# A change to a kernel

A Trainium2 kernel in raw Bass. Each change is traced through the code before it is run; then its result is given, and at the end why.

## The inputs

From the reference program:

~~~python
kernel_name = 'mk_macaron_d2_jaxref_r8_84f7f8'
~~~

The reference program's inputs, by name, type and shape:

~~~text
L0_attn_x: float32 [2, 1024, 128]
L0_attn_Wq: float32 [128, 128]
L0_attn_Wk: float32 [128, 128]
L0_attn_Wv: float32 [128, 128]
L0_attn_Wo: float32 [128, 128]
L0_attn_Wg: float32 [16, 128]
L0_attn_bg: float32 [16]
L0_ffn_Wr: float32 [128, 8]
L0_ffn_br: float32 [8]
L0_ffn_W1: float32 [8, 128, 128]
L0_ffn_b1: float32 [8, 128]
L0_ffn_W2: float32 [8, 128, 128]
L0_ffn_b2: float32 [8, 128]
L1_attn_Wq: float32 [128, 128]
L1_attn_bq: float32 [128]
L1_attn_Wk: float32 [128, 128]
L1_attn_bk: float32 [128]
L1_attn_Wv: float32 [128, 128]
L1_attn_bv: float32 [128]
L1_attn_gamma: float32 [128]
L1_attn_beta: float32 [128]
L1_ffn_Wr: float32 [128, 8]
L1_ffn_W1: float32 [8, 128, 512]
L1_ffn_b1: float32 [8, 512]
L1_ffn_W2: float32 [8, 512, 128]
L1_ffn_b2: float32 [8, 128]
~~~

## The kernel

This version passes the check below. Parts that the changes do not touch are left out, as marked.

~~~python
from contextlib import ExitStack
import concourse.bass as bass
from concourse import mybir
ALU = mybir.AluOpType
ACT = mybir.ActivationFunctionType
AX = mybir.AxisListType
F32 = mybir.dt.float32
BF16 = mybir.dt.bfloat16
U32 = mybir.dt.uint32
I32 = mybir.dt.int32
P = 128
B, S = 2, 1024
N = B * S
T = N // P
TB = S // P
E = 8
CAP = N // E
F1 = 512
FB = F1 // P
NT = T + E - 1
H, DH = 16, 8
# ... lines 22 to 25 left out
WB = F1 + FB * P + FB
# ... lines 27 to 44 left out
HALVES = ((0, T // 2), (T // 2, T))
PARTS = (HALVES, HALVES, HALVES, ((0, T),))
ZSTEPS = [GR // 2 * NS + Z0 + n for n in range(16)] + [3 * GR // 4 * NS + Z0 + n for n in range(9)]
ROOTS = {4: (0, 8, 2), 13: (0, 8, 4), 18: (8, 12, 5), 23: (8, 12, 6)}
COLS = {}
def _columns():
    at = 0
    for name, width in (
        ("ident", P), ("tri", P), ("r8", P), ("r16", P), ("e256", P), ("jt", P), ("ti", NT * 2 * E), ("ids", T + 1),
        ("f0_wr", E), ("f0_br", E), ("f0_b1", E), ("f1_wr", E), ("a0_bg", 1), ("a1_bq", 1), ("a1_bk", 1),
        ("f0_w1", E * P), ("f0_w2", E * P), ("f0_b2", E * P),
        ("a0_wq", P), ("a0_wk", P), ("a0_wg", P), ("a0_wv", DH * P), ("a0_wo", P), ("hsum", 2 * 32),
        ("a1_wq", P), ("a1_wk", P), ("a1_wv", P), ("a1_bv", P), ("a1_gamma", P), ("a1_beta", P),
# ... lines 58 to 64 left out
def part_number(k, p):
    return sum(len(x) for x in PARTS[:k]) + p + 1
# ... lines 67 to 84 left out
def attention_plan():
    turns = attention_turns()
    plan, at, held = [], 0, []
# ... lines 88 to 119 left out
def macaron_kernel(nc, x_in, params, f1_pack, f1_b2, out):
    with ExitStack() as ctx:
        def sb(name, shape, dt=F32):
            return ctx.enter_context(nc.sbuf_tensor(name, shape, dt))
        def sem(name):
            return ctx.enter_context(nc.semaphore(name))
        X = sb("X", [P, T, P])
        XN = sb("XN", [P, T, P + 1])
        XNT = sb("XNT", [P, N])
        C = sb("C", [P, NCOL])
        TRI = sb("TRI", [P, P], BF16)
        ONES = sb("ONES", [P, P], BF16)
# ... lines 132 to 136 left out
        FILL = sb("FILL", [P, P + 1])
# ... lines 138 to 150 left out
        PRD = sb("PRD", [P, E, T])
# ... lines 152 to 171 left out
        SCATI = sb("SCATI", [P, T], U32)
        GATHI = sb("GATHI", [P, T], U32)
        ARENA = sb("ARENA", [P, 32768])
        class Carve:
            def __init__(self):
                self.at = 0
            def __call__(self, *shape):
                size = 1
                for s in shape:
                    size *= s
                a = ARENA[:, self.at:self.at + size]
                self.at += size
                assert self.at <= 32768
                return a
            def bf(self, size):
                a = ARENA[:, self.at:self.at + size // 2].bitcast(BF16)
                self.at += size // 2
                assert self.at <= 32768
                return a
        WEIGHTS = 32768 - E * WB
        WT = ARENA[:, WEIGHTS:WEIGHTS + E * WB]
        m = Carve()
        XG = m(T * P).rearrange("p (t d) -> p t d", t=T)
        YG = m(T * P).rearrange("p (t d) -> p t d", t=T)
        XS = m(NT * (P + 1)).rearrange("p (t d) -> p t d", t=NT)
        XST = m(NT * P)
        EO = m(NT * P).rearrange("p (t d) -> p t d", t=NT)
        HB = m(2 * F1).rearrange("p (r f) -> p r f", r=2)
        HG = m(2 * F1).rearrange("p (r f) -> p r f", r=2)
# ... lines 201 to 206 stand in the diff
        RL = m(2 * 512).rearrange("p (r n) -> p r n", r=2)
        EXQ = m(2 * 512).rearrange("p (r n) -> p r n", r=2)
        ST = m(2 * S).rearrange("p (r n) -> p r n", r=2)
        QS = m(8 * S).rearrange("p (r n) -> p r n", r=8)
        Y = m(2 * S).rearrange("p (b n) -> p b n", b=2)
        m = Carve()
        Q3 = m.bf(Q3R * 4 * S).rearrange("p (r g n) -> p r g n", r=Q3R, g=4)
        K3 = m.bf(Q3R * 4 * S).rearrange("p (r g n) -> p r g n", r=Q3R, g=4)
        SPLIT = m.at
        PT = m(NPT * 512).rearrange("p (r n) -> p r n", r=NPT)
        MD = m(NPT * P).rearrange("p (r n) -> p r n", r=NPT)
        ZT = m(2 * S).rearrange("p (r n) -> p r n", r=2)
        m.at = max(m.at, SPLIT + 7 * 512 + 2 * 3 * N // 2)
        V9 = m(T * H * 9).rearrange("p (t h j) -> p t h j", t=T, h=H)
        BQS = m(1)
# ... lines 222 to 229 left out
        assert m.at <= WEIGHTS
        sp0 = ARENA[:, SPLIT:SPLIT + 7 * 512 + 2 * 3 * N // 2]
        QF = sp0[:, 0:4 * 512].rearrange("p (r n) -> p r n", r=4)
        RF = sp0[:, 4 * 512:7 * 512].rearrange("p (r n) -> p r n", r=3)
# ... lines 234 to 242 stand in the diff
        def col(name, k=None, n=None):
            at, width = COLS[name]
            if k is None:
                return C[:, at:at + width]
            return C[:, at + k:at + k + n]
# ... lines 248 to 250 left out
        rest_loaded = sem("rest_loaded")
        consts_made = sem("consts_made")
        fill_made = sem("fill_made")
# ... lines 254 to 259 stand in the diff
        pool_step = sem("pool_step")
        act_step = sem("act_step")
        var_ready = sem("var_ready")
# ... lines 263 to 270 left out
        lg_ready = sem("lg_ready")
        ex_ready = sem("ex_ready")
        mask_ready = sem("mask_ready")
        counts_done = sem("counts_done")
        index_ready = sem("index_ready")
        gath_ready = sem("gath_ready")
# ... lines 277 to 283 stand in the diff
        hid_biased = sem("hid_biased")
# ... lines 285 to 291 stand in the diff
        x_updated = sem("x_updated")
        g_done = sem("g_done")
        g_ready = sem("g_ready")
# ... lines 295 to 329 left out
        z_copied = sem("z_copied")
        z_turned = sem("z_turned")
        z_scaled = sem("z_scaled")
# ... lines 333 to 344 stand in the diff
        def feature_parts(n):
            if n < 4:
                return RL[:, n % 2, :], EXQ[:, n % 2, :]
            return (RL, EXQ)[n // 6][:, n % 2, :], PS[:, n, :]
        def before(k, per0, per1):
            return min(k, 2) * per0 + max(k - 2, 0) * per1
# ... lines 351 to 353 left out
        score_number = {x: n for n, x in enumerate(scores)}
# ... lines 355 to 366 left out
        for n, x in enumerate(plan):
# ... lines 368 to 370 left out
            elif x[0] in "BM":
                banks = (4, 5, 6) if n < last_tile else (0, 1, 2, 3, 4, 5, 6)
                bank = min(banks, key=lambda b: users.get(b, (-1, None))[0])
# ... lines 374 to 384 left out
        def head_number(hh):
            G, g = divmod(hh, 4)
# ... lines 387 to 389 left out
        def _(sp):
            for a in range(0, T, 4):
                sp.dma_start(X[:, a:a + 4, :], x_rows[:, a:a + 4, :]).then_inc(x_loaded[a // 4], 16)
# ... lines 393 to 400 stand in the diff
                sp.wait_ge(x_updated, T)
                for e in range(E):
# ... lines 403 to 417 stand in the diff
            def soft():
                def store_part(b, w, a):
                    half = slice(b * S, (b + 1) * S)
                    for place in ((a,), (a, a + 3))[w and a < 2]:
                        sp.dma_start((qd, kd)[w][:, place, :, half], PART[:, w, a, half]
# ... lines 423 to 426 left out
                def load_q(G):
                    b, ring = G // NG, G % Q3R
                    q = qd[heads_of(G), :, :, b * S:(b + 1) * S].rearrange("g a d n -> (a d) g n")
                    sp.wait_ge(parts_stored[b][0], 3 * 16)
                    for c in range(3):
                        sp.dma_start(Q3[3 * DH * c:3 * DH * (c + 1), ring, :, :], q).then_inc(ring_loaded[ring], 16)
                def load_k(G):
                    b, ring = G // NG, G % Q3R
                    sp.wait_ge(parts_stored[b][1], 5 * 16)
                    for c in range(3):
                        k = kd[heads_of(G), c:c + 3, :, b * S:(b + 1) * S].rearrange("g a d n -> (a d) g n")
                        sp.dma_start(K3[3 * DH * c:3 * DH * (c + 1), ring, :, :], k).then_inc(ring_loaded[ring], 16)
                for w in range(2):
                    sp.wait_ge(part0_done, 2 * (w + 1))
                    store_part(0, w, 0)
                    sp.wait_ge(part1_done, 2 * (w + 1))
                    store_part(0, w, 1)
                    sp.wait_ge(part2_done, 2 * (w + 1))
# ... lines 445 to 447 left out
                sp.wait_ge(ring_loaded[0], 6 * 16)
                for r in range(3):
                    sp.dma_start(K3[MR + r:MR + r + 1, :, :, :].rearrange("o r g n -> o (r g n)"),
                                 ONES[0:Q3R * 4 * S // P, :]).then_inc(ones_loaded, 16)
                for w in range(2):
                    sp.wait_ge(late_parts, 2 * (w + 1))
# ... lines 454 to 458 left out
                for x in plan:
                    if x[0] == "M":
# ... lines 461 to 463 left out
                        sp.wait_ge(m_copied, maxima_number[hh, h] + 1)
                        sp.dma_start(Q3[MR:MR + 3, G % Q3R, g, tiles[0] * P:(tiles[-1] + 1) * P],
                                     MT[0:3 * len(tiles), hh % 4, :]).then_inc(m_rows[hh % 4], 16)
                    if x[0] == "V" and x[1] % NS == NS - 1:
                        G = x[1] // NS
                        if G + Q3R < GR:
                            sp.wait_ge(pv_done, NS * (G + 1))
# ... lines 471 to 479 left out
            for t in range(0, T, 4):
                sp.wait_ge(x_updated, T * 3 + t + 4)
                sp.dma_start(out_rows[:, t:t + 4, :], X[:, t:t + 4, :]).then_inc(out_stored, 16)
            sp.wait_ge(out_stored, 16 * T // 4)
        @block.tensor
        def _(pe):
            ident = col("ident")
            def norm_turned(ln, kind, k):
                wr = col("f0_wr" if kind == "ffn0" else "f1_wr")
                def logits(c):
                    pe.wait_ge(xt_copied, 4 * ln + c + 1)
                    bank = 2 if k == 3 or c < 2 else 4
                    for t in range(4 * c, 4 * c + 4):
                        i = nc.tensor.matmul(PS[:, bank, t * E:(t + 1) * E], XNT[:, t * P:(t + 1) * P], wr,
                                             start=True, stop=True)
                    return i
                def gates(c):
                    pe.wait_ge(rest_loaded, 16)
                    pe.wait_ge(xt_copied, 4 * ln + c + 1)
                    nc.tensor.matmul(PS[:, 4 + c, :], col("a0_wg"), XNT[:, c * 512:(c + 1) * 512],
                                     start=True, stop=True).then_inc(g_done, 1)
                def turn(c):
                    pe.wait_ge(xn_ready, T * ln + 4 * c + 4)
                    if 4 * ln + c >= 2:
                        pe.wait_ge(xt_copied, 4 * ln + c - 1)
                    for t in range(4 * c, 4 * c + 4):
                        i = nc.tensor.transpose(PS[:, c % 2, (t % 4) * P:(t % 4 + 1) * P], XN[:, t, 0:P], ident)
                    i.then_inc(xt_turned, 1)
                if ln == 5:
# ... lines 509 to 516 left out
                    logits(3).then_inc(logits_done, 1)
                    counts(k, 0)
                elif kind in ("ffn0", "ffn1"):
# ... lines 520 to 522 left out
                    logits(1).then_inc(logits_done, 1)
# ... lines 524 to 532 left out
                    logits(3).then_inc(logits_done, 1)
                    counts(k, 1)
                else:
                    for c in range(T // 4):
                        turn(c)
# ... lines 538 to 540 left out
                        gates(T // 4 - 1)
            def counts(k, p):
                a, b = PARTS[k][p]
                mask = MASKB[:, a * E:b * E]
                at, width = 2 * a * E, (b - a) * E
                pe.wait_ge(mask_ready, part_number(k, p))
                nc.tensor.matmul(PS[:, 3 + 2 * p, at:at + width], TRI[:, :], mask, start=True, stop=True)
                nc.tensor.matmul(PS[:, 3 + 2 * p, at + width:at + 2 * width], ONES[:, :], mask, start=True,
                                 stop=True).then_inc(counts_done, 1)
            def moe(kind, ln, k):
                chunks = chunks_of(kind)
# ... lines 552 to 591 stand in the diff
                owner = {}
                def up1(i):
                    n = (k - 2) * NT + i
                    owner[i] = pe.value_load(OWNERI[0:1, i:i + 1], min_val=0, max_val=E - 1)
                    pe.wait_ge(xs_copied, nb + i // 4 + 1)
# ... lines 597 to 603 left out
                    ins.then_inc(hid_done, 1)
                def down1(i):
                    pe.wait_ge(hid_active, base + i + 1)
                    if i >= 2:
                        pe.wait_ge(eo_copied, base + i - 1)
# ... lines 609 to 613 left out
                    ins.then_inc(eo_done, 1)
# ... lines 615 to 623 left out
            def linear(ln):
                pe.wait_ge(xt_copied, 4 * ln + 4)
                pe.wait_ge(rest_loaded, 16)
                def features(n):
# ... lines 628 to 630 left out
                    bank = (2, 3, 0, 1, 4, 5, 6, 7)[n]
                    nc.tensor.matmul(PS[:, bank, :], col(("a0_wk", "a0_wq")[w]),
                                     XNT[:, c * 512:(c + 1) * 512], start=True, stop=True).then_inc(qk_done, 1)
# ... lines 634 to 686 left out
            def soft(ln):
                pe.wait_ge(xt_copied, 4 * ln + 4)
                for n in range(8):
# ... lines 690 to 692 left out
                    nc.tensor.matmul(PS[:, n % 4, :], col(("a1_wq", "a1_wk")[w]),
                                     XNT[:, c * 512:(c + 1) * 512], start=True, stop=True).then_inc(proj_done, 1)
# ... lines 695 to 721 left out
                for x in plan:
# ... lines 723 to 727 left out
                    elif kind in "BM":
                        bank = bank_of[x]
# ... lines 730 to 740 left out
                    elif kind == "M":
                        pe.wait_ge(m_split, maxima_number[k, i] + 1)
                        at, width = unit_columns(i)
                        o = PS[0:width, bank, 0:P // 2].bitcast(BF16)
                        nc.tensor.transpose(o, M3[:, k % 4, at:at + width], IDB[:, :]).then_inc(m_turned, 1)
                    elif kind == "T":
                        pe.wait_ge(z_copied, 4 * (k + 1))
                        for c in range(8 * i, 8 * i + 8):
                            src = ZT[:, :, :].rearrange("p a (r c) -> p c a r", c=16)[:, c]
# ... lines 750 to 763 left out
                    elif kind == "V":
# ... lines 765 to 778 left out
                        for lo, hi, what in parts:
                            if what == "masked":
                                pe.wait_ge(b_masked, masked_before(k + 1))
                            for g in range(4):
                                b, h = head_number(4 * G + g)
                                r = (4 * k + g) % NPT
                                v, width = V9[:, b * TB + j, h, :], 9
                                probs = PT[:, r, lo:hi]
                                if what == "denominator":
                                    v, width = ONE8, 32
                                elif what == "masked":
                                    v, width, probs = v[:, 0:DH], DH, MD[:, r, :]
# ... lines 791 to 805 left out
        def _(act):
# ... lines 807 to 809 left out
            def std(c):
# ... lines 811 to 813 left out
                nc.scalar.activation(RSTD[:, 4 * c:4 * c + 4], MV[:, 4 * c:4 * c + 4, 1], ACT.Sqrt,
                                     bias=EPS1[:, :]).then_inc(std_ready, 1)
            def copy_y(b):
                for c in range(2):
                    act.wait_ge(sums_done, 2 * (b + 1) + (c if b == B - 1 else 0))
                    nc.scalar.copy(Y[:, b, c * 512:(c + 1) * 512], PS[:, 4 + 2 * b + c, :]).then_inc(y_copied, 1)
            def norm_turned(ln, after_soft):
# ... lines 821 to 823 left out
                for c in range(T // 4):
# ... lines 825 to 833 left out
                    nc.scalar.copy(XNT[:, c * 512:(c + 1) * 512], PS[:, c % 2, :]).then_inc(xt_copied, 1)
            def moe(kind, k):
                if kind == "ffn0":
                    for p, (a, b) in enumerate(PARTS[k]):
                        act.wait_ge(lg_ready, part_number(k, p))
                        nc.scalar.activation(EX[:, a:b, :], LG[:, a:b, :], ACT.Exp).then_inc(ex_ready, 1)
                else:
                    act.wait_ge(lg_ready, part_number(k, len(PARTS[k]) - 1))
                    nc.scalar.activation(EX[:, :, :], LG[:, :, :], ACT.Exp).then_inc(ex_ready, 1)
                chunks = chunks_of(kind)
                nb = before(k, len(chunks_of("ffn0")), len(chunks_of("ffn1")))
# ... lines 845 to 863 stand in the diff
                def copy_w1(i):
                    owner = act.value_load(OWNERI[0:1, i:i + 1], min_val=0, max_val=E - 1)
                    if i >= 2:
                        act.wait_ge(hid_done, base + i - 1)
                    nc.scalar.copy(W1[:, i % 2, :], WT[:, bass.ds(owner * WB, F1)]).then_inc(w1_copied, 1)
                copy_w1(0)
                for i in range(NT):
                    if i + 1 < NT:
                        copy_w1(i + 1)
                    if i % 4 == 0 and i // 4 + 2 < len(chunks):
                        copy_turned(i // 4 + 2)
                    act.wait_ge(hid_biased, (k - 2) * NT + i + 1)
                    if i >= 2:
                        act.wait_ge(eo_done, base + i - 1)
                    nc.scalar.activation(HG[:, i % 2, :], HB[:, i % 2, :], ACT.Gelu).then_inc(hid_active, 1)
            def linear():
                for c in range(4):
                    act.wait_ge(g_done, c + 1)
                    nc.scalar.activation(GT[:, c * 512:(c + 1) * 512], PS[:, 4 + c, :], ACT.Sigmoid,
                                         bias=col("a0_bg")).then_inc(g_ready, 1)
                for n in range(8):
# ... lines 885 to 889 left out
                    bank = (2, 3, 0, 1, 4, 5, 6, 7)[n]
                    relu, power = feature_parts(n)
                    nc.scalar.activation(relu, PS[:, bank, :], ACT.Relu, scale=scale).then_inc(relu_done, 1)
                    if n >= 4:
                        act.wait_ge(relu_done, n + 1)
                    nc.scalar.activation(power, PS[:, bank, :], ACT.Exp, scale=scale).then_inc(exq_done, 1)
                copy_y(0)
            def soft():
                act.wait_ge(v9_ones, 1)
                nc.scalar.activation(BQS[:, :], col("a1_bq"), ACT.Copy, scale=S ** -0.5).then_inc(act_step, 1)
                act.wait_ge(act_step, 1)
                for n in range(8):
# ... lines 902 to 906 left out
                    nc.scalar.activation(QF[:, n % 4, :], PS[:, n % 4, :], ACT.Identity,
                                         bias=(BQS[:, :], col("a1_bk"))[w], scale=(S ** -0.5, 1.0)[w]).then_inc(qf_done, 1)
                    act.wait_ge(qf_done, n + 1)
                    nc.scalar.copy(PART[:, w, 0, four], QF[:, n % 4, :]).then_inc(part0_done, 1)
                for x in plan:
                    kind, k, i = x
                    if kind == "M":
                        act.wait_ge(m_turned, maxima_number[k, i] + 1)
                        before = rows_stored(k, i) - 16
                        if before:
                            act.wait_ge(m_rows[k % 4], before)
                        width = unit_columns(i)[1]
# ... lines 919 to 933 left out
                    elif kind == "V" and k % NS in (TB - 1, NS - 1):
# ... lines 935 to 938 left out
                        nc.scalar.copy(ZT[:, G % 2, half * 512:(half + 1) * 512], PS[:, 7, :]).then_inc(z_copied, 1)
# ... lines 940 to 949 left out
        def _(dve):
# ... lines 951 to 994 left out
            def constants():
                dve.wait_ge(early_loaded, 16)
                nc.vector.tensor_copy(TRI[:, :], col("tri")).then_inc(consts_made, 1)
                nc.vector.tensor_copy(IDB[:, :], col("ident")).then_inc(consts_made, 1)
                nc.vector.memset(ONES[:, :], 1.0).then_inc(consts_made, 1)
                ids = col("ids")
                nc.vector.tensor_copy(FILL[:, P:P + 1].bitcast(U32), ids[:, T:T + 1]).then_inc(fill_made, 1)
# ... lines 1002 to 1010 left out
            def add_expert(k, t):
                if k < 2:
                    dve.wait_ge(gathered[t], 16 * (k + 1))
                else:
                    dve.wait_ge(y_loaded[t // 4], 16 * (k - 1))
                nc.vector.scalar_tensor_tensor(out=X[:, t, :], in0=YG[:, t, :], scalar=EFF[:, t:t + 1],
                                               in1=X[:, t, :], op0=ALU.mult, op1=ALU.add).then_inc(x_updated, 1)
# ... lines 1018 to 1080 left out
                    dve.wait_ge(first_roots, 2 if piece < 16 else 4)
                    write_xn(piece - 14 if piece < 16 else 2)
            def chosen(k, p):
                a, b = PARTS[k][p]
                n, flat = b - a, slice(a * E, b * E)
                dve.wait_ge(logits_done, part_number(k, p))
                logits = PS[:, 2 + 2 * p, flat].rearrange("p (t e) -> p t e", e=E)
                lg = LG[:, a:b, :]
                if k < 2:
                    br = col("f0_br").unsqueeze(1).to_broadcast([P, n, E])
                    link(nc.vector.tensor_tensor(lg, logits, br, ALU.add))
                else:
                    link(nc.vector.tensor_copy(lg, logits))
                link(nc.vector.tensor_reduce(LMAX[:, a:b], lg, AX.X, ALU.max))
                nc.vector.tensor_tensor(lg, lg, LMAX[:, a:b].unsqueeze(2).to_broadcast([P, n, E]),
                                        ALU.subtract).then_inc(lg_ready, 1)
                dve.wait_ge(lg_ready, part_number(k, p))
                link(nc.vector.tensor_scalar(HIT[:, flat], lg.rearrange("p t e -> p (t e)"), -(2.0 ** -25), None,
                                             ALU.is_ge))
                link(nc.vector.tensor_tensor_scan(NTH[:, flat], col("r8", 0, n * E), HIT[:, flat], 0.0,
                                                  ALU.mult, ALU.add))
                over_e = "p (t e) -> p e t"
                link(nc.vector.scalar_tensor_tensor(out=MASK[:, :, a:b], in0=NTH[:, flat].rearrange(over_e, e=E),
                                                    scalar=1.0, in1=HIT[:, flat].rearrange(over_e, e=E),
                                                    op0=ALU.is_equal, op1=ALU.mult))
                nc.vector.tensor_copy(MASKB[:, flat].rearrange("p (e t) -> p e t", e=E), MASK[:, :, a:b]
                                      ).then_inc(mask_ready, 1)
            def gated(k, p):
                a, b = (0, T) if k >= 2 else PARTS[k][p]
                dve.wait_ge(ex_ready, 2 * k + p + 1 if k < 2 else k + 3)
                link(nc.vector.tensor_reduce(SUM[:, a:b], EX[:, a:b, :], AX.X, ALU.add))
                link(nc.vector.reciprocal(GATE[:, a:b], SUM[:, a:b]))
            def ranked(k, p):
                a, b = PARTS[k][p]
                n, flat = b - a, slice(a * E, b * E)
                dve.wait_ge(counts_done, part_number(k, p))
                at, width = 2 * a * E, n * E
                behind, total = PS[:, 3 + 2 * p, at:at + width], PS[:, 3 + 2 * p, at + width:at + 2 * width]
                restart = col("r8" if n == 8 else "r16", 0, width)
                link(nc.vector.tensor_tensor_scan(INCL[:, flat], restart, total, 0.0, ALU.mult, ALU.add))
                link(nc.vector.tensor_tensor(POS[:, flat], INCL[:, flat], behind, ALU.add))
                by_e = "p (e t) -> p e t"
                return POS[:, flat].rearrange(by_e, e=E), INCL[:, flat].rearrange(by_e, e=E)[:, :, n - 1:n]
            def spread(a, n):
                return a.unsqueeze(2).to_broadcast([P, E, n])
            def slots0(k, p):
                a, b = PARTS[k][p]
# ... lines 1128 to 1131 left out
                link(nc.vector.tensor_tensor(PRD[:, :, part], col("e256").rearrange("p (e t) -> p e t", e=E)[:, :, part],
# ... lines 1133 to 1146 left out
                nc.vector.tensor_copy(SCATI[:, part], SCAT[:, part]).then_inc(index_ready, 1)
                for t in range(a, b):
                    nc.vector.tensor_scalar(XG[:, t, :], XN[:, t, 0:P], GATE[:, t:t + 1], None,
                                            ALU.mult).then_inc(xg_ready, 1)
                link(nc.vector.tensor_tensor(GATH[:, part], SLOT[:, part], KEPT[:, part], ALU.mult))
                nc.vector.tensor_copy(GATHI[:, part], GATH[:, part]).then_inc(gath_ready, 1)
# ... lines 1153 to 1158 left out
            def slots1(k, p):
                a, b = PARTS[k][p]
                part, n = slice(a, b), b - a
                slots = PRD[:, :, part]
# ... lines 1163 to 1187 left out
                nc.vector.tensor_copy(SCATI[:, part], SLOT[:, part]).then_inc(index_ready, 1)
# ... lines 1189 to 1193 left out
            def owners(k):
# ... lines 1195 to 1199 left out
                if len(PARTS[k]) == 2:
                    link(nc.vector.tensor_scalar(OVER[:, :], OWNER[:, :], float(E), -float(E), ALU.is_ge, ALU.mult))
                    link(nc.vector.tensor_tensor(OWNER[:, :], OWNER[:, :], OVER[:, :], ALU.add))
                nc.vector.tensor_scalar(OWNERI[:, :], OWNER[:, :], float(E - 1), None, ALU.min
                                        ).then_inc(owner_ready, 1)
            def moe(kind, k):
                if kind == "ffn0":
                    for p in range(len(PARTS[k])):
                        slots0(k, p)
                else:
                    slots1(k, len(PARTS[k]) - 1)
# ... lines 1211 to 1225 stand in the diff
                    dve.wait_ge(owner_ready, k - 1)
                    owner = {}
                    def biased(i):
                        owner[i] = dve.value_load(OWNERI[0:1, i:i + 1], min_val=0, max_val=E - 1)
                        dve.wait_ge(hid_done, base + i + 1)
                        if i >= 2:
                            dve.wait_ge(hid_active, base + i - 1)
                        b1 = WT[:, bass.ds(owner[i] * WB + F1 + FB * P, FB)].unsqueeze(2).to_broadcast([P, FB, P])
                        nc.vector.tensor_tensor(HB[:, i % 2, :].rearrange("p (f n) -> p f n", f=FB),
                                                PS[:, 4 + i % 2, :].rearrange("p (f n) -> p f n", f=FB), b1,
                                                ALU.add).then_inc(hid_biased, 1)
                    biased(0)
                    for i in range(NT):
                        if i + 1 < NT:
                            biased(i + 1)
                        dve.wait_ge(eo_done, base + i + 1)
                        nc.vector.tensor_tensor(EO[:, i, :], PS[:, 6 + i % 2, 0:P], B2[:, bass.ds(owner[i] * P, P)],
                                                ALU.add).then_inc(eo_copied, 1)
            def linear():
# ... lines 1245 to 1256 left out
                for n in range(B * DH):
# ... lines 1258 to 1267 left out
                    if n + 1 < B * DH:
                        nc.vector.tensor_tensor_scan(ST[:, n % 2, :], GT[:, b * S:(b + 1) * S], in_bank(n), 0.0,
                                                     ALU.mult, ALU.add).then_inc(state_done, 1)
                n, low, high = B * DH - 1, slice(0, 512), slice(512, S)
                gate, state = GT[:, S:2 * S], ST[:, n % 2, :]
                nc.vector.tensor_tensor_scan(state[:, low], gate[:, low], in_bank(n)[:, low], 0.0,
                                             ALU.mult, ALU.add).then_inc(state_done, 1)
                dve.wait_ge(state_done, n + 1)
                nc.vector.tensor_tensor_scan(state[:, high], gate[:, high], in_bank(n)[:, high], state[:, 511:512],
                                             ALU.mult, ALU.add).then_inc(state_done, 1)
# ... lines 1278 to 1280 left out
            def soft():
# ... lines 1282 to 1290 left out
                for c in range(4):
                    dve.wait_ge(vproj_done, c + 1)
                    nc.vector.tensor_tensor(
# ... lines 1294 to 1296 left out
                        ALU.add).then_inc(v9_ready, 1)
# ... lines 1298 to 1334 left out
                    before_norm = after_soft
            for t in range(T):
                add_expert(3, t)
# ... lines 1338 to 1367 stand in the diff
                    pool.wait_ge(qk_ready, 4 * (b + 1))
                    pool.wait_ge(state_done, n + 1)
                    if n >= 8:
# ... lines 1371 to 1374 left out
            def soft():
# ... lines 1376 to 1395 left out
                for c in range(T // 4):
                    four = X[:, 4 * c:4 * c + 4, :]
                    beta = col("a1_beta").unsqueeze(1).to_broadcast([P, 4, P])
                    nc.gpsimd.tensor_tensor(four, four, beta, ALU.add).then_inc(beta_added, 1)
# ... lines 1400 to 1438 left out
            nc.gpsimd.memset(FILL[:, 0:P], 0.0).then_inc(fill_made, 1)
# ... lines 1440 to 1447 left out
def kernel(**inputs):
# ... lines 1449 to 1454 left out
    def rows(v):
        return np.broadcast_to(v.reshape(1, -1), (P, v.size))
    k, q = np.arange(P)[:, None], np.arange(P)[None, :]
    w1, w2 = g["L1_ffn_W1"], g["L1_ffn_W2"]
# ... lines 1459 to 1480 left out
    for name, (_, width) in COLS.items():
# ... lines 1482 to 1494 left out
~~~

## The check

Each version is built for the chip and then run in the instruction-level simulator with its race detector on. The run must end, and the outputs must be finite and agree with the reference within bounds. A version can fail by a data race, a semaphore race, a deadlock, NaN or inf, wrong values, a read of memory that it has not written, or a refusal by the build. The simulator fills memory that was never written with NaN and refuses most reads of bytes that still belong to an earlier tile.

## Change 1, to the kernel above

~~~diff
--- before.py
+++ after.py
@@ -201,6 +201,13 @@
         W1 = m(2 * F1).rearrange("p (r f) -> p r f", r=2)
         assert m.at <= WEIGHTS
         m = Carve()
+        m(2 * T * P)
+        XS0 = m(2 * T * P).rearrange("p (t d) -> p t d", t=2 * T)
+        XST0 = m(2 * T * P)
+        EO0 = m(2 * T * P).rearrange("p (t d) -> p t d", t=2 * T)
+        HG0 = m(2 * CAP).rearrange("p (r f) -> p r f", r=2)
+        assert m.at <= WEIGHTS
+        m = Carve()
         KT = m(N)
         QT = m(N)
         GT = m(N)
@@ -234,9 +241,9 @@
         PART = sp0[:, 7 * 512:].bitcast(BF16).rearrange("p (w a n) -> p w a n", w=2, a=3)
         Z = XNT[:, :].rearrange("p (t d) -> p t d", t=T)
         PS = ctx.enter_context(nc.psum_tensor("PS", [P, 8, 512], F32))
-        sx = [nc.dram_tensor("slots_x", [T * P, P], F32, kind="Internal").ap()] * 2
-        sx += [nc.dram_tensor(f"slots_x{k}", [NT * P, P + 1], F32, kind="Internal").ap() for k in (2, 3)]
-        sy = nc.dram_tensor("slots_y", [T * P, P], F32, kind="Internal").ap()
+        sx0 = [nc.dram_tensor(f"slots_x0{p}", [T * P, P], F32, kind="Internal").ap() for p in range(2)]
+        sx = {k: nc.dram_tensor(f"slots_x{k}", [NT * P, P + 1], F32, kind="Internal").ap() for k in (2, 3)}
+        sy = [nc.dram_tensor(f"slots_y{p}", [T * P, P], F32, kind="Internal").ap() for p in range(2)]
         ty = nc.dram_tensor("tokens_y", [N, P], F32, kind="Internal").ap()
         qd = nc.dram_tensor("q_parts", [H, 3, DH, N], BF16, kind="Internal").ap()
         kd = nc.dram_tensor("k_parts", [H, 5, DH, N], BF16, kind="Internal").ap()
@@ -254,6 +261,7 @@
         eps_made = sem("eps_made")
         ids_made = sem("ids_made")
         slots_filled = [sem(f"slots_filled{k}") for k in range(4)]
+        scattered0 = [sem(f"scattered0{p}") for p in range(2)]
         y_loaded = [sem(f"y_loaded{c}") for c in range(4)]
         y_scattered = sem("y_scattered")
         dve_step = sem("dve_step")
@@ -277,7 +285,7 @@
         owner_ready = sem("owner_ready")
         xg_ready = sem("xg_ready")
         scattered = sem("scattered")
-        xs_loaded = [sem(f"xs_loaded{k}") for k in range(6)]
+        xs_loaded = [sem(f"xs_loaded{k}") for k in range(8)]
         xs_turned = sem("xs_turned")
         xs_copied = sem("xs_copied")
         hid_done = sem("hid_done")
@@ -285,7 +293,7 @@
         hid_active = sem("hid_active")
         eo_done = sem("eo_done")
         eo_copied = sem("eo_copied")
-        eo_stored = sem("eo_stored")
+        eo_stored = [sem(f"eo_stored{p}") for p in range(2)]
         w_loaded = sem("w_loaded")
         w1_copied = sem("w1_copied")
         gathered = [sem(f"gathered{k}") for k in range(T)]
@@ -333,12 +341,13 @@
         out_stored = sem("out_stored")
         x_rows = x_in.rearrange("(t p) d -> p t d", p=P)
         out_rows = out.rearrange("(t p) d -> p t d", p=P)
-        sx_rows = [a.rearrange("(t p) d -> p t d", p=P) for a in sx]
+        sx0_rows = [a.rearrange("(t p) d -> p t d", p=P) for a in sx0]
+        sx_rows = {k: a.rearrange("(t p) d -> p t d", p=P) for k, a in sx.items()}
         ty_rows = ty.rearrange("(t p) d -> p t d", p=P)
-        sy_rows = sy.rearrange("(t p) d -> p t d", p=P)
+        sy_rows = [a.rearrange("(t p) d -> p t d", p=P) for a in sy]
         STAGES = (("ffn0", 0, 0), ("lin", 1, None), ("ffn0", 2, 1), ("ffn1", 3, 2), ("soft", 4, None), ("ffn1", 5, 3))
         def tiles_of(kind):
-            return T if kind == "ffn0" else NT
+            return 2 * T if kind == "ffn0" else NT
         def chunks_of(kind):
             n = tiles_of(kind)
             return [(a, min(a + 4, n)) for a in range(0, n, 4)]
@@ -393,8 +402,9 @@
             sp.wait_ge(x_loaded[3], 16)
             sp.dma_start(C[:, EARLY:FFN0], params[:, EARLY:FFN0]).then_inc(ffn0_loaded, 16)
             sp.wait_ge(fill_made, 2)
-            for k, n, width in ((0, T, P), (2, NT, P + 1), (3, NT, P + 1)):
-                sp.dma_start(sx_rows[k], FILL[:, 0:width].unsqueeze(1).to_broadcast([P, n, width])
+            for k, rows, n, width in ((0, sx0_rows[0], T, P), (1, sx0_rows[1], T, P),
+                                      (2, sx_rows[2], NT, P + 1), (3, sx_rows[3], NT, P + 1)):
+                sp.dma_start(rows, FILL[:, 0:width].unsqueeze(1).to_broadcast([P, n, width])
                              ).then_inc(slots_filled[k], 16)
             sp.dma_start(C[:, FFN0:NCOL], params[:, FFN0:NCOL]).then_inc(rest_loaded, 16)
             def load_experts():
@@ -403,15 +413,21 @@
                     sp.dma_start(WT[:, e * WB:(e + 1) * WB], f1_pack[e]).then_inc(w_loaded, 16)
                 sp.dma_start(B2[:, :], f1_b2[:, :]).then_inc(w_loaded, 16)
             def moe(kind, k):
-                sp.wait_ge(scattered, 16 * T * (k + 1))
+                if kind == "ffn0":
+                    for p in range(2):
+                        sp.wait_ge(scattered0[p], 16 * (T // 2) * (k + 1))
+                        for c in range(4):
+                            sp.dma_start(XS0[:, T * p + 4 * c:T * p + 4 * c + 4, :], sx0_rows[p][:, 4 * c:4 * c + 4, :]
+                                         ).then_inc(xs_loaded[4 * p + c], 16)
+                    for n in range(2 * E):
+                        p, e = divmod(n, E)
+                        sp.wait_ge(eo_copied, before(k, 2 * E, NT) + n + 1)
+                        sp.dma_start(sy_rows[p][:, 2 * e:2 * e + 2, :], EO0[:, 2 * n:2 * n + 2, :]
+                                     ).then_inc(eo_stored[p], 16)
+                    return
+                sp.wait_ge(scattered, 16 * T * (k - 1))
                 for c, (a, b) in enumerate(chunks_of(kind)):
-                    width = P if kind == "ffn0" else P + 1
-                    sp.dma_start(XS[:, a:b, 0:width], sx_rows[k][:, a:b, :]).then_inc(xs_loaded[c], 16)
-                if kind == "ffn0":
-                    for e in range(E):
-                        sp.wait_ge(eo_copied, before(k, E, NT) + e + 1)
-                        sp.dma_start(sy_rows[:, 2 * e:2 * e + 2, :], EO[:, 2 * e:2 * e + 2, :]).then_inc(eo_stored, 16)
-                    return
+                    sp.dma_start(XS[:, a:b, :], sx_rows[k][:, a:b, :]).then_inc(xs_loaded[c], 16)
                 sp.wait_ge(y_scattered, 16 * NT * (k - 1))
                 for c in range(T // 4):
                     sp.dma_start(YG[:, 4 * c:4 * c + 4, :], ty_rows[:, 4 * c:4 * c + 4, :]).then_inc(y_loaded[c], 16)
@@ -552,40 +568,45 @@
                 nb = before(k, len(chunks_of("ffn0")), len(chunks_of("ffn1")))
                 def turn(c):
                     a, b = chunks[c]
-                    pe.wait_ge(xs_loaded[c], 16 * (k + 1 if c < 4 else k - 1))
+                    pe.wait_ge(xs_loaded[c], 16 * (k + 1))
                     if c >= 2:
                         pe.wait_ge(xs_copied, nb + c - 1)
                     for t in range(a, b):
-                        i = nc.tensor.transpose(PS[:, c % 2, (t - a) * P:(t - a + 1) * P], XS[:, t, 0:P], ident)
+                        src = XS0[:, t, :] if kind == "ffn0" else XS[:, t, 0:P]
+                        i = nc.tensor.transpose(PS[:, c % 2, (t - a) * P:(t - a + 1) * P], src, ident)
                     i.then_inc(xs_turned, 1)
-                base = before(k, E, NT)
+                base = before(k, 2 * E, NT)
                 if kind == "ffn0":
                     pe.wait_ge(ffn0_loaded, 16)
                     w1, w2 = col("f0_w1"), col("f0_w2")
-                    def up(e):
-                        pe.wait_ge(xs_copied, nb + e // 2 + 1)
-                        if e >= 2:
-                            pe.wait_ge(hid_active, base + e - 1)
-                        nc.tensor.matmul(PS[:, 4 + e % 2, 0:CAP], w1[:, e * P:(e + 1) * P],
-                                         XST[:, e * CAP:(e + 1) * CAP], start=True, stop=True).then_inc(hid_done, 1)
-                    def down(e):
-                        pe.wait_ge(hid_active, base + e + 1)
-                        if e >= 2:
-                            pe.wait_ge(eo_copied, base + e - 1)
+                    def up(n):
+                        e = n % E
+                        pe.wait_ge(xs_copied, nb + n // 2 + 1)
+                        if n >= 2:
+                            pe.wait_ge(hid_active, base + n - 1)
+                        nc.tensor.matmul(PS[:, 4 + n % 2, 0:CAP], w1[:, e * P:(e + 1) * P],
+                                         XST0[:, n * CAP:(n + 1) * CAP], start=True, stop=True).then_inc(hid_done, 1)
+                    def down(n):
+                        e = n % E
+                        pe.wait_ge(hid_active, base + n + 1)
+                        if n >= 2:
+                            pe.wait_ge(eo_copied, base + n - 1)
                         for s in range(2):
-                            i = nc.tensor.matmul(PS[:, 6 + e % 2, s * P:(s + 1) * P],
-                                                 HG[:, e % 2, s * P:(s + 1) * P],
+                            i = nc.tensor.matmul(PS[:, 6 + n % 2, s * P:(s + 1) * P],
+                                                 HG0[:, n % 2, s * P:(s + 1) * P],
                                                  w2[:, e * P:(e + 1) * P], start=True, stop=True)
                         i.then_inc(eo_done, 1)
                     turn(0)
                     turn(1)
-                    for e in range(E):
-                        if e % 2 == 0 and e // 2 + 2 < len(chunks):
-                            turn(e // 2 + 2)
-                        up(e)
-                        if e >= 1:
-                            down(e - 1)
-                    down(E - 1)
+                    for n in range(2 * E):
+                        if n % 2 == 0 and n // 2 + 2 < len(chunks):
+                            if n // 2 + 2 == 4:
+                                down(n - 1)
+                            turn(n // 2 + 2)
+                        up(n)
+                        if n >= 1 and n != 4:
+                            down(n - 1)
+                    down(2 * E - 1)
                     return
                 pe.wait_ge(w_loaded, 16 * (E + 1))
                 pe.wait_ge(owner_ready, k - 1)
@@ -845,19 +866,20 @@
                 def copy_turned(c):
                     a, b = chunks[c]
                     act.wait_ge(xs_turned, nb + c + 1)
-                    nc.scalar.copy(XST[:, a * P:b * P], PS[:, c % 2, 0:(b - a) * P]).then_inc(xs_copied, 1)
+                    out = XST0 if kind == "ffn0" else XST
+                    nc.scalar.copy(out[:, a * P:b * P], PS[:, c % 2, 0:(b - a) * P]).then_inc(xs_copied, 1)
                 copy_turned(0)
                 copy_turned(1)
-                base = before(k, E, NT)
+                base = before(k, 2 * E, NT)
                 if kind == "ffn0":
-                    for e in range(E):
-                        if e % 2 == 0 and e // 2 + 2 < len(chunks):
-                            copy_turned(e // 2 + 2)
-                        act.wait_ge(hid_done, base + e + 1)
-                        if e >= 2:
-                            act.wait_ge(eo_done, base + e - 1)
-                        nc.scalar.activation(HG[:, e % 2, 0:CAP], PS[:, 4 + e % 2, 0:CAP], ACT.Relu,
-                                             bias=col("f0_b1", e, 1)).then_inc(hid_active, 1)
+                    for n in range(2 * E):
+                        if n % 2 == 0 and n // 2 + 2 < len(chunks):
+                            copy_turned(n // 2 + 2)
+                        act.wait_ge(hid_done, base + n + 1)
+                        if n >= 2:
+                            act.wait_ge(eo_done, base + n - 1)
+                        nc.scalar.activation(HG0[:, n % 2, :], PS[:, 4 + n % 2, 0:CAP], ACT.Relu,
+                                             bias=col("f0_b1", n % E, 1)).then_inc(hid_active, 1)
                     return
                 act.wait_ge(w_loaded, 16 * (E + 1))
                 act.wait_ge(owner_ready, k - 1)
@@ -1211,15 +1233,15 @@
                     owners(k)
                     gated(k, 0)
                     link(nc.vector.tensor_scalar(EFF[:, :], GATE[:, :], 0.5, None, ALU.mult))
-                base = before(k, E, NT)
+                base = before(k, 2 * E, NT)
                 if kind == "ffn0":
                     dve.wait_ge(ffn0_loaded, 16)
-                    for e in range(E):
-                        dve.wait_ge(eo_done, base + e + 1)
+                    for n in range(2 * E):
+                        dve.wait_ge(eo_done, base + n + 1)
                         nc.vector.tensor_tensor(
-                            EO[:, 2 * e:2 * e + 2, :],
-                            PS[:, 6 + e % 2, 0:2 * P].rearrange("p (s d) -> p s d", s=2),
-                            col("f0_b2", e * P, P).unsqueeze(1).to_broadcast([P, 2, P]), ALU.add
+                            EO0[:, 2 * n:2 * n + 2, :],
+                            PS[:, 6 + n % 2, 0:2 * P].rearrange("p (s d) -> p s d", s=2),
+                            col("f0_b2", n % E * P, P).unsqueeze(1).to_broadcast([P, 2, P]), ALU.add
                         ).then_inc(eo_copied, 1)
                 else:
                     dve.wait_ge(w_loaded, 16 * (E + 1))
@@ -1338,30 +1360,35 @@
         @block.gpsimd
         def _(pool):
             def moe(kind, k):
-                src = XG if kind == "ffn0" else XN
-                slots = tiles_of(kind) * P
-                pool.wait_ge(slots_filled[k if k > 1 else 0], 16)
+                if kind == "ffn0":
+                    for p, (a, b) in enumerate(PARTS[k]):
+                        pool.wait_ge(index_ready, part_number(k, p))
+                        pool.wait_ge(slots_filled[p], 16)
+                        for t in range(a, b):
+                            pool.wait_ge(xg_ready, T * k + t + 1)
+                            pool.indirect_dma_start(sx0[p], bass.IndirectOffsetOnAxis(ap=SCATI[:, t:t + 1], axis=0),
+                                                    XG[:, t, :], None, bounds_check=T * P - 1, oob_is_err=False
+                                                    ).then_inc(scattered0[p], 16)
+                    for p, (a, b) in enumerate(PARTS[k]):
+                        pool.wait_ge(gath_ready, 2 * k + p + 1)
+                        pool.wait_ge(eo_stored[p], 16 * E * (k + 1))
+                        for t in range(a, b):
+                            pool.indirect_dma_start(YG[:, t, :], None, sy[p],
+                                                    bass.IndirectOffsetOnAxis(ap=GATHI[:, t:t + 1], axis=0),
+                                                    bounds_check=T * P - 1, oob_is_err=False).then_inc(gathered[t], 16)
+                    return
+                pool.wait_ge(slots_filled[k], 16)
                 for p, (a, b) in enumerate(PARTS[k]):
                     pool.wait_ge(index_ready, part_number(k, p))
                     for t in range(a, b):
-                        if kind == "ffn0":
-                            pool.wait_ge(xg_ready, T * k + t + 1)
                         pool.indirect_dma_start(sx[k], bass.IndirectOffsetOnAxis(ap=SCATI[:, t:t + 1], axis=0),
-                                                src[:, t, :], None, bounds_check=slots - 1, oob_is_err=False
+                                                XN[:, t, :], None, bounds_check=NT * P - 1, oob_is_err=False
                                                 ).then_inc(scattered, 16)
-                if kind == "ffn1":
-                    for i in range(NT):
-                        pool.wait_ge(eo_copied, before(k, E, NT) + i + 1)
-                        pool.indirect_dma_start(ty, bass.IndirectOffsetOnAxis(ap=XS[:, i, P:P + 1].bitcast(U32), axis=0),
-                                                EO[:, i, :], None, bounds_check=N - 1, oob_is_err=False
-                                                ).then_inc(y_scattered, 16)
-                    return
-                pool.wait_ge(gath_ready, 2 * k + 2)
-                pool.wait_ge(eo_stored, 16 * before(k + 1, E, NT))
-                for t in range(T):
-                    pool.indirect_dma_start(YG[:, t, :], None, sy[0:slots, :],
-                                            bass.IndirectOffsetOnAxis(ap=GATHI[:, t:t + 1], axis=0),
-                                            bounds_check=slots - 1, oob_is_err=False).then_inc(gathered[t], 16)
+                for i in range(NT):
+                    pool.wait_ge(eo_copied, before(k, 2 * E, NT) + i + 1)
+                    pool.indirect_dma_start(ty, bass.IndirectOffsetOnAxis(ap=XS[:, i, P:P + 1].bitcast(U32), axis=0),
+                                            EO[:, i, :], None, bounds_check=N - 1, oob_is_err=False
+                                            ).then_inc(y_scattered, 16)
             def linear():
                 for n in range(B * DH):
                     b = n // DH
~~~

### Trace

1. The diff in order.
   - Carve: XS0, XST0, EO0 and HG0 at the front of ARENA.
   - DRAM: `slots_x0{p}` and `slots_y{p}`, one per half.
   - Semaphores: `scattered0[p]`, `xs_loaded` with 8 entries, `eo_stored[p]`.
   - `tiles_of("ffn0")` becomes 32.
   - SP: four fills; loads per half; 16 stores.
   - PE: 16 up/down steps on banks 4/5 and 6/7, with 8 turns on banks 0/1.
   - ACT: 8 turned copies into XST0, 16 Relu steps.
   - DVE: 16 EO0 additions; `base` uses 2*E.
   - Pool: scatter and gather per half; the ffn1 part is kept.

2. ARENA. The skipped 4096 words cover XG and YG. XS0 is 4096..8192, XST0 8192..12288, EO0 12288..16384, HG0 16384..16896. WB is 512+512+4 = 1028, so WEIGHTS is 32768-8224 = 24544. The assertion holds, and the expert weights are untouched.

3. Are there reads of unwritten DRAM? Both sx0 arrays get 16 row tiles of zero fill, and Pool waits `slots_filled[p]` for p = 0 and 1. In the second ffn0, old slots hold finite values. The 8 stores of each half write two row tiles each, so all 16 of `sy_rows[p]` are written before `eo_stored[p]` reaches 16*8*(k+1). A half-1 token whose rank continues after half 0 lands in its own slot of sx0[1], and the same number gathers from sy[1]. This closes.

4. Counts. Each round has 8 chunks, so `nb` is 0 for k=0, 8 for k=1, 16 for k=2 and 22 for k=3. `base` is 0, 16, 32, 55. `xs_loaded[4*p+c]` gains 16 per ffn0 round. Entries 0..5 then gain 16 for each ffn1, matching `16 * (k + 1)`; entries 6 and 7 serve only ffn0. SP's ffn1 wait `16 * T * (k - 1)` is 256 at k=2, and `scattered` now starts there. `scattered0[0]` is awaited at 128 and 256, its full totals. Each load waits for the full count, as the DMA completion rule asks.

5. Does the PE order deadlock? At n=0 come turn(2) and up(0); at n=3 come up(3) and down(2). At n=4, `n // 2 + 2 == 4` gives down(3), turn(4), up(4), and `n != 4` skips the second down(3). down(3) needs `hid_active` base+4. ACT's n=3 needs `hid_done` base+4 and `eo_done` base+2, both already issued. ACT's n=4 needs `xs_turned` nb+5, which turn(4) gives after `xs_loaded[4]`. At n=12 turn(7) needs `xs_copied` nb+6, given by ACT's copy 5 at n=6. The last is down(15), needing `hid_active` base+16 and `eo_copied` base+14. There is no cycle.

6. Ring reuse. up(n) waits `hid_active` base+n-1, so the Relu of n-2 has left bank 4+n%2. HG0 is rewritten after `eo_done` base+n-1, so down(n-2) is finished. down(n) waits `eo_copied` base+n-1, so banks 6 and 7 are free of DVE. Turn c waits for copy c-2. All close inside the loop; the first trips n=0 and n=1 have no such wait and depend on what used banks 4 and 5 before.

7. What used banks 4 and 5 before n=0 and n=1? For k<3, `logits` puts chunks 2 and 3 into bank 4. `counts(k, 1)` writes `PS[:, 3 + 2 * p, ...]`, which is bank 5. DVE's `chosen(k, 1)` reads bank 4 and then raises `mask_ready`. PE waits on that inside `counts(k, 1)`, before moe starts, so up(0) into bank 4 is ordered after the logits read.

8. Bank 5 has another reader. `ranked(k, 1)` waits `counts_done` and reads `PS[:, 5, at:at + width]` as `behind`, and the next columns as `total`. For p=1, a=8 and b=16, so `at` is 128 and width is 64: columns 128..256. up(1) writes `PS[:, 4 + n % 2, 0:CAP]`, which is bank 5, columns 0..256. The columns overlap, and the bank is shared in any case.

9. Does anything order up(1) behind that read? up(1) waits `xs_copied` nb+1, from ACT's copy of chunk 0. That copy waits `xs_turned` nb+1, and turn(0) waits `xs_loaded[0]` at 16*(k+1). SP issues that load after `scattered0[0]` reaches 128*(k+1). Pool's part-0 loop needs `slots_filled[0]`, from SP's fill, and otherwise only `index_ready` for part 0 and `xg_ready` up to T*k+8, both raised within `slots0(k, 0)`. DVE runs `slots0(k, 0)` and then `slots0(k, 1)`, and the second half's rank is needed only in the latter. The exact call line is in omitted lines 1133 to 1146, but its p and `counts_done` value belong to half 1.

10. Could another wait cover it? The ACT prologue waits `lg_ready` for both halves, but that comes from `chosen`, before the rank. `ffn0_loaded` is a constant load. `if n >= 2` leaves up(1) without a `hid_active` wait. `counts(k, 1)` on PE precedes the DVE read and is no proof of it. The old SP line `sp.wait_ge(scattered, 16 * T * (k + 1))` supplied the edge: all 16 scatters included half 1, whose `index_ready` follows the rank read. The diff removed that for half 0, so up(1) and DVE's rank read are unordered. The Trainium skill's PSUM page says two engines on one bank and quadrant must be kept apart by a semaphore.

11. Remaining places. Linear's ARENA readers before the k=1 loads: XG is written in DVE's moe, whose calls follow the visible linear scans of GT. The full chain through the norm is partly omitted, so no fault is claimed. EO0 stores for k=0 finish before gather, X update and later reuse. Per-half gather targets are disjoint YG rows. Pool still touches no PSUM, and new operands keep two or three dims with legal fp32 dtypes.

12. Weighing. The index arithmetic, semaphore totals and loop order hold. The unordered pair is up(1) against `ranked(k, 1)` in bank 5, already at k=0. In time the DVE read probably comes first because several DMAs lie between, so values may be right, but no semaphore states it. The forecast is a data race report on PSUM bank 5.

Verdict before the run: it fails with a data race (chance of passing: 12 in 100).

### Result

The version failed with a data race.

~~~text
PsumBankConflict: PSUM bank conflict (core 0): PE WRITE(PS) and the earlier DVE READ(PS) both use PSUM bank 5, partitions 0-31, and nothing orders them: the earlier instruction is DVE instruction #102 and engine PE is only synchronized with DVE instructions through #96.
Prior Instruction I-9988 : DVE TensorTensor wait:S[dve_step]>=38 out=[dt.float32@POS_set+64:[[128, 128], [1, 64]]] in=[dt.float32@INCL_set+64:[[128, 128], [1, 64]], dt.float32@PS_set+2688:[[4096, 128], [1, 64]]] op=AluOpType.add  update:S[dve_step]++1
Current Instruction I-488 :  PE Matmult wait:S[xs_copied]>=1 out=[dt.float32@PS_set+2560:[[4096, 128], [1, 256]]] in=[dt.float32@ARENA_set+8448:[[32768, 128], [1, 256]], dt.float32@C_set+1316:[[6628, 128], [1, 128]]] start_tensor_calc=True stop_tensor_calc=True tile_size=(128, 128) tile_position=(0, 0)  update:S[hid_done]++1
~~~

## Trying a fix

Steps 8 to 10 found this fault. DVE #102 is the `POS` addition of `ranked(0, 1)`, reading `PS` from 2688; PE I-488 is `up(1)`, writing 256 columns from 2560, bank 5. PE has synchronized only through #96, so `up(1)` needs half 1's `index_ready`.

~~~diff
--- before.py
+++ after.py
@@ -583,4 +583,6 @@
                         e = n % E
                         pe.wait_ge(xs_copied, nb + n // 2 + 1)
+                        if n == 1:
+                            pe.wait_ge(index_ready, part_number(k, 1))
                         if n >= 2:
                             pe.wait_ge(hid_active, base + n - 1)
~~~

`index_ready` reaches `part_number(k, 1)`, 2 or 4, only after both bank 5 reads, so `up(1)` follows them in both ffn0 rounds. DVE raises it before its expert additions, from counts PE has already issued, so no cycle is visible. Later increments follow the counted ones on DVE. Half 0 still loads independently of half 1. The main remaining risk is a second ordering fault hidden by the first, likely around arena reuse at k=1. Chance of passing: 84 in 100.

The patched version passed the check.

The run confirms that one wait before `up(1)` closes the reported pair and that no deadlock follows; the patched version was not run on a chip. That `index_ready` comes after both bank 5 reads rests on left-out lines, which the forecast states as fact; the pass, with no other wait added, bears it out. The wait cures the fault. It gives up the overlap of `up(1)` to `up(3)` with half 1's ranking, while the per-half loads and `up(0)` stay free. From `down(2)` on there was no such overlap to lose: `down(2)` waits for DVE's first expert addition, which comes after both `slots0` calls.

## Why change 1 failed

The rule is in the message and the Trainium skill's PSUM page: two engines on one bank and quadrant need an ordering. Before the change, SP's wait for all 16 scatters supplied it, because half 1's scatters wait for half 1's `index_ready`, which the pass of the patch shows to be raised after its rank.

On a chip the skill page gives PSUM_COLLISION and wrong data if the accesses coincide, and a late read would take hidden sums as counts. Half 0's scatters, load, turn and copy likely delay `up(1)` past the read, so actual harm is not run.

The trace in hindsight. Steps 8 to 10 decided it, and they hold: the columns overlap in one bank, and the wait for all 16 scatters is gone.

One false step. Step 5: "At n=12 turn(7) needs `xs_copied` nb+6". With `n // 2 + 2`, turn(7) comes at n=10; at n=12 the value is 8, which fails `< len(chunks)`. The wait value nb+6 is right, and the absence of a cycle is unaffected.

Step 9 rested on omitted lines for where the half 1 rank is called; the result settles that it is unordered with `up(1)`. Step 11's reuse of ARENA after `linear` was left open on omitted lines; the printed failure does not settle it, but the patched version keeps that carve and passes the check.

To carry over. When a load that waited for a whole scatter is split into halves, check every PSUM bank that the now earlier matmuls write against the other half's reads and writes by other engines, which the whole wait may have ordered, as here by way of the index semaphore.
